# A change to a kernel

A Trainium2 kernel in raw Bass. Each change is traced through the code before it is run; then its result is given, and at the end why.

## The inputs

From the reference program:

~~~python
kernel_name = 'mk_perceiver_d1_seqx_r4_761e1c'
~~~

The reference program's inputs, by name, type and shape:

~~~text
x: float32 [2, 256, 256]
ctx_1024: float32 [2, 4096, 256]
L0_xattn_w_q: float32 [256, 256]
L0_xattn_w_kv: float32 [256, 32]
L0_xattn_w_concat: float32 [256, 256]
L0_attn_W_qkv: float32 [256, 3072]
L0_attn_b_qkv: float32 [3072]
L0_attn_W_out: float32 [1024, 256]
L0_attn_b_out: float32 [256]
L0_ffn_gate_w: float32 [16, 256]
L0_ffn_gate_bias: float32 [16]
L0_ffn_Wg: float32 [16, 128, 256]
L0_ffn_Wu: float32 [16, 128, 256]
L0_ffn_Wd: float32 [16, 256, 128]
L0_ffn_Ws_g: float32 [256, 256]
L0_ffn_Ws_u: float32 [256, 256]
L0_ffn_Ws_d: float32 [256, 256]
~~~

## The kernel

This version passes the check below. Parts that the changes do not touch are left out, as marked.

~~~python
from contextlib import ExitStack
import numpy as np
import concourse.bass as bass
from concourse import mybir
ALU = mybir.AluOpType
ACT = mybir.ActivationFunctionType
AX = mybir.AxisListType.X
F32 = mybir.dt.float32
BF16 = mybir.dt.bfloat16
I32 = mybir.dt.int32
P = 128
B, L, D = 2, 256, 256
S = 4096
T = B * L // P
KD = D // P
XH, XD = 16, 16
NP6 = 6
XK = NP6 * XD
MR = 3
KT = S // P
CW = 512
NCH = XH * L // CW
NBLK = CW // P
KC = S // 512
AHEAD = NBLK + 1
QUADS = KT // 4
# ... lines 27 to 29 left out
NPAIR = AH // 2
AQ = KD * 3 * P
E, I = 16, 128
NE = E + 2
EU = KD * 2 * P
NG, TG, TOPK = 4, 2, 4
EPS = 1e-5
RSQRT_MAGIC = float(0x5F3759DF)
# ... lines 38 to 43 stand in the diff
    def loop(self, turn, per):
        self.start, self.per, self.extra = self.n, per, turn * per
    def end(self, turns):
        assert self.n - self.start == self.per, (self.n - self.start, self.per)
        self.n += self.per * (turns - 1)
        self.extra = 0
    def step(self, ins):
        self.n += 1
        ins.then_inc(self.sem, 1)
        self.eng.wait_ge(self.sem, self.extra + self.n)
def build(nc, x, ctxT, w_q, w_kv, w_cat, w_qkv, b_qkv, w_out, b_out, gate_wT, gate_b, w_up, w_down, out):
    with ExitStack() as stack:
        def sb(name, shape, dt=F32):
            return stack.enter_context(nc.sbuf_tensor(name, shape, dt))
        def sem(name):
# ... lines 59 to 67 stand in the diff
        xs = sb("xs", [P, T, D])
        xn = sb("xn", [P, T, D])
        xnT = sb("xnT", [P, KD, B * L])
        st6 = sb("st6", [P, T, 6])
        mv = sb("mv", [P, T, 2])
        rv = sb("rv", [P, T])
        ry = sb("ry", [P, T])
        rt = sb("rt", [P, T])
        wq = sb("wq", [P, KD, D])
        wkv = sb("wkv", [P, KD, 2 * XD])
        wcat = sb("wcat", [P, KD, D])
# ... lines 79 to 85 stand in the diff
        qparts = sb("qparts", [XK + MR, B * XH * L], BF16)
# ... lines 87 to 94 stand in the diff
        oden = sb("oden", [P, NBLK])
        O = sb("O", [P, T, D])
        wA = [sb(f"wA{i}", [P, AQ]) for i in range(2)]
        wO = [sb(f"wO{i}", [P, D]) for i in range(2)]
        qz = [sb(f"qz{i}", [P, 2, B * L]) for i in range(2)]
        kTb = [sb(f"kTb{i}", [P, B * L]) for i in range(2)]
        vTb = sb("vTb", [P, B * L])
        vn = [sb(f"vn{i}", [P, T, P]) for i in range(2)]
# ... lines 103 to 107 left out
        bo2 = sb("bo2", [1, 2, D])
        one_row = sb("one_row", [1, P])
        wU = [sb(f"wU{i}", [P, EU]) for i in range(2)]
        wD = [sb(f"wD{i}", [P, D]) for i in range(2)]
        gwT = sb("gwT", [P, KD, E])
        gb = sb("gb", [P, E])
        cw = sb("cw", [P, T, NE])
        sp_ = Pb[:, 0:2, :].rearrange("p a (c k) -> p (a c) k", k=512)
        spT = Pb[:, 2, :].rearrange("p (a k) -> p a k", a=2)
        aT = [Pb[:, 3, 0:512], Pb[:, 3, 512:1024]]
        hsil = [Pb[:, 0, 0:512], Pb[:, 0, 512:1024]]
        hT = [Pb[:, 1, 0:512], Pb[:, 1, 512:1024]]
        x_in, wq_in, wkv_in = sem("x_in"), sem("wq_in"), sem("wkv_in")
        late_in = sem("late_in")
        ctx_in = [[sem(f"ctx_in{b}{s}") for s in range(2)] for b in range(B)]
        wA_in, wO_in, wU_in, wD_in = ([sem(f"{n}_in{i}") for i in range(2)] for n in ("wA", "wO", "wU", "wD"))
        out_done = sem("out_done")
# ... lines 125 to 133 stand in the diff
        acc_saved, accT_ps, accT_read = sem("acc_saved"), sem("accT_ps"), sem("accT_read")
        o_done, oT_ps, oT_done, y_ps = sem("o_done"), sem("oT_ps"), sem("oT_done"), sem("y_ps")
        proj_ps, q_moved, k_moved, v_moved = sem("proj_ps"), sem("q_moved"), sem("k_moved"), sem("v_moved")
        vn_ps, vn_done = sem("vn_ps"), sem("vn_done")
        s_ps, s_max, s_exp, s_norm = sem("s_ps"), sem("s_max"), sem("s_exp"), sem("s_norm")
        pT_ps, pT_done, av_ps, aT_done, ao_ps = sem("pT_ps"), sem("pT_done"), sem("av_ps"), sem("aT_done"), sem("ao_ps")
        wO_used = sem("wO_used")
# ... lines 141 to 152 stand in the diff
                    sp.dma_start(ctx[b][:, :, c], ctxT[b].rearrange("(k p) s -> p k s", p=P)[:, :, c]
                                 ).then_inc(ctx_in[b][s], 16)
            sp.dma_start(wcat[:], w_cat.rearrange("(k p) n -> p k n", p=P)).then_inc(late_in, 16)
            sp.dma_start(gwT[:], gate_wT.rearrange("(k p) n -> p k n", p=P)).then_inc(late_in, 16)
            def load(buf, src, n, landed):
                row = src[n] if isinstance(n, int) else src[bass.ds(n, 1)].rearrange("o p n -> (o p) n")
                sp.dma_start(buf[:], row).then_inc(landed, 16)
            for i in range(2):
# ... lines 161 to 165 left out
            sp.dma_start(bqkv[:], b_qkv).then_inc(late_in, 16)
            for j in range(2):
                sp.dma_start(bo2[:, j, :], b_out.rearrange("(o n) -> o n", o=1)).then_inc(late_in, 16)
            sp.dma_start(gb[:], gate_b.rearrange("(o n) -> o n", o=1).broadcast_to([P, E])
                         ).then_inc(late_in, 16)
            with sp.Fori(0, NPAIR // 2 - 1) as i:
                for par in range(2):
                    sp.wait_ge(proj_ps, i * 6 + (3 * par + 3))
                    load(wA[par], w_qkv, i * 2 + (par + 2), wA_in[par])
                    sp.wait_ge(wO_used, i * 2 + (par + 1))
                    load(wO[par], w_out, i * 2 + (par + 2), wO_in[par])
            with sp.Fori(0, NE // 2 - 1) as i:
                for par in range(2):
                    sp.wait_ge(up_ps, i * 2 + (par + 1))
                    load(wU[par], w_up, i * 2 + (par + 2), wU_in[par])
                    sp.wait_ge(down_ps, i * 2 + (par + 1))
                    load(wD[par], w_down, i * 2 + (par + 2), wD_in[par])
            sp.wait_ge(down_read, 2 * NE)
            sp.dma_start(out_dram, xs[:]).then_inc(out_done, 16)
            sp.wait_ge(out_done, 16)
        @block.gpsimd
        def _(pool):
            ch = Chain(pool, pool_chain)
            for m in (ident, identb):
                ch.step(nc.gpsimd.memset(m[:], 0.0))
                nc.gpsimd.affine_select(out=m[:], in_=m[:], compare_op=ALU.not_equal, fill=1.0, base=0,
                                        pattern=[[-1, P]], channel_multiplier=1).then_inc(ident_done, 1)
                pool.wait_ge(ident_done, 1 if m is ident else 2)
            for b in range(B):
                ch.step(nc.gpsimd.memset(V[b][:], 0.0))
# ... lines 196 to 204 stand in the diff
            def norm_T(n):
                pe.wait_ge(ln_done, n)
                for k in range(KD):
                    for t in range(T):
                        last = tr(half[k][:, t * P:(t + 1) * P], xn[:, t, k * P:(k + 1) * P], ident[:])
                last.then_inc(xnT_ps, 1)
            def kv_proj(b, s):
                n = 2 * b + s
                kv, nat = half[2], half[3]
                pe.wait_ge(ctx_in[b][s], 16)
                if n == 0:
                    pe.wait_ge(wkv_in, 16)
                if n >= 1:
                    pe.wait_ge(kvT_done, n)
                for k in range(KD):
                    for j in range(4):
                        c = s * (S // 2) + j * 512
# ... lines 222 to 257 stand in the diff
                pe.wait_ge(exp_done, n * 2 + 2)
                for j in range(4):
                    t = 4 * quad + j
                    last = mm(ACC[32 * j:32 * j + 32, :], V[b][:, t, :],
                              Pb[:, (2 * quad + j // 2) % 4, (j % 2) * 512:(j % 2) * 512 + 512],
                              start=(quad == 0), stop=(quad == QUADS - 1))
# ... lines 264 to 282 stand in the diff
                            t = 2 * u + j
                            last = mm(pairS[u % 2][:, j * 512:(j + 1) * 512],
# ... lines 285 to 291 stand in the diff
                        weighted(b, v - 1, g * QUADS + (v - 1))
# ... lines 293 to 348 stand in the diff
                with pe.Fori(0, NCH - 3) as i:
                    chunk(b, None, i + (b * NCH + 1))
                chunk(b, NCH - 2, b * NCH + NCH - 2)
                chunk(b, NCH - 1, b * NCH + NCH - 1)
            G = B * NCH
            weighted(B - 1, QUADS - 1, G * QUADS - 1)
            sums_T(G - 1)
            pe.wait_ge(o_done, B * NCH)
            for k in range(KD):
                for t in range(T):
                    last = tr(half[k][:, t * P:(t + 1) * P], O[:, t, k * P:(k + 1) * P], ident[:])
            last.then_inc(oT_ps, 1)
            pe.wait_ge(oT_done, 1)
            pe.wait_ge(late_in, 16 * 6)
            for t in range(T):
                for k in range(KD):
                    last = mm(half[2 + t // 2][:, (t % 2) * D:(t % 2 + 1) * D], xnT[:, k, t * P:(t + 1) * P],
                              wcat[:, k, :], start=(k == 0), stop=(k == KD - 1))
            last.then_inc(y_ps, 1)
            norm_T(2)
            PJ, SB, PTB, AOB, OUTB = [half[0], half[1]], [half[2], half[3]], XB[0], XB[1], [ACC, MISC]
            pe.wait_ge(xnT_done, 2)
            def proj(p, par, turn, which):
                if which == 0:
                    pe.wait_ge(wA_in[par], turn * 16 + 16)
                if not (isinstance(p, int) and p == 0 and which < 2):
                    pe.wait_ge(proj_free[which], p + (1 if which == 2 else 0))
                for k in range(KD):
                    c = (k * 3 + which) * P
                    last = mm(PJ_of(par, which), wA[par][:, c:c + P], xnT[:, k, :], start=(k == 0), stop=(k == KD - 1))
# ... lines 379 to 382 left out
            def v_rows(p, par):
                pe.wait_ge(v_moved, p + 1)
                for t in range(T):
                    last = tr(PJ_of(par, 2)[:, t * P:(t + 1) * P], vTb[:, t * P:(t + 1) * P], ident[:])
                last.then_inc(vn_ps, 1)
            def attn_scores(p, par, u):
# ... lines 389 to 394 left out
                for hf in range(2):
                    q0 = b * L + hf * P
# ... lines 397 to 467 left out
            for t in range(T):
                for k in range(KD):
                    last = mm(MISC[:, t * E:(t + 1) * E], xnT[:, k, t * P:(t + 1) * P], gwT[:, k, :],
                              start=(k == 0), stop=(k == KD - 1))
            last.then_inc(gate_ps, 1)
            GB, UB, DB = [half[0], half[1]], [half[2], half[3]], [XB[0], XB[1]]
            def up(e, par, turn):
                pe.wait_ge(wU_in[par], turn * 16 + 16)
                if not (isinstance(e, int) and e < 2):
                    pe.wait_ge(hT_done, e - 1)
                for w, dst in ((0, GB), (1, UB)):
                    for k in range(KD):
                        c = (k * 2 + w) * P
                        last = mm(dst[par], wU[par][:, c:c + P], xnT[:, k, :], start=(k == 0), stop=(k == KD - 1))
                last.then_inc(up_ps, 1)
            def down(e, par, turn):
                pe.wait_ge(wD_in[par], turn * 16 + 16)
                pe.wait_ge(hT_done, e + 1)
                for t in range(T):
                    if t % 2 == 0 and not (isinstance(e, int) and e == 0):
                        pe.wait_ge(down_read, e * 2 + (t // 2 - 1))
                    last = mm(DB[t // 2][:, (t % 2) * D:(t % 2 + 1) * D], hT[par][:, t * P:(t + 1) * P],
# ... lines 490 to 496 left out
            with pe.Fori(1, NE // 2 - 1) as i:
                up(i * 2 + 1, 1, i)
                down(i * 2, 0, i)
                up(i * 2 + 2, 0, i + 1)
                down(i * 2 + 1, 1, i)
            up(NE - 1, 1, NE // 2 - 1)
            down(NE - 2, 0, NE // 2 - 1)
            down(NE - 1, 1, NE // 2 - 1)
# ... lines 505 to 512 stand in the diff
            def kv_move(b, s):
                n = 2 * b + s
                act.wait_ge(kv_ps, n + 1)
# ... lines 516 to 530 stand in the diff
                    act.wait_ge(accT_ps, g)
                A(accS[:], ACC[:], ACT.Copy).then_inc(acc_saved, 1)
            def chunk(c, g):
                zero = isinstance(g, int) and g == 0
                for u in range(KT // 2):
# ... lines 536 to 562 stand in the diff
                    chunk(None, i + (b * NCH + 1))
                chunk(NCH - 2, b * NCH + NCH - 2)
                chunk(NCH - 1, b * NCH + NCH - 1)
            sums_move(B * NCH - 1)
            act.wait_ge(oT_ps, 1)
            A(xnT[:].rearrange("p k n -> p (k n)"), pairS[0][:], ACT.Copy).then_inc(oT_done, 1)
            norm_move(2)
            PJ, SB = [half[0], half[1]], [half[2], half[3]]
            def qkv_move(p, par):
                src = [PJ[(3 * par + w) % 2] for w in range(3)]
                bias = lambda w: bqkv[:, w, bass.ds(p, 1)]
                return src, bias
            def q_move(p, par):
                src, bias = qkv_move(p, par)
                act.wait_ge(proj_ps, p * 3 + 1)
                if not (isinstance(p, int) and p < 2):
                    act.wait_ge(s_ps, p * 4 - 4)
                for h in range(2):
                    r = slice(64 * h, 64 * h + 64)
                    last = A(qz[par][r, h, :], src[0][r, :], ACT.Identity, bias=bqkv[r, 0, bass.ds(p, 1)])
                last.then_inc(q_moved, 1)
            def v_move(p, par):
                src, bias = qkv_move(p, par)
                act.wait_ge(proj_ps, p * 3 + 3)
                if not (isinstance(p, int) and p < 1):
                    act.wait_ge(vn_ps, p)
                A(vTb[:], src[2], ACT.Identity, bias=bias(2)).then_inc(v_moved, 1)
            def exps(p, u):
                act.wait_ge(s_max, p * 4 + (u + 1))
                if not (isinstance(p, int) and p == 0):
                    act.wait_ge(pT_ps, p * 4 + (u - 3))
                for hf in range(2):
                    last = A(sp_[:, u, hf * L:(hf + 1) * L], SB[u % 2][:, hf * L:(hf + 1) * L], ACT.Exp,
                             bias=snb[:, u, hf:hf + 1], scale=1.0 / np.sqrt(AD), accum_out=sden[:, u, hf:hf + 1])
                last.then_inc(s_exp, 1)
            def pair(p, par, nxt):
# ... lines 599 to 609 left out
                A(aT[par], XB[1][:], ACT.Copy).then_inc(aT_done, 1)
            act.wait_ge(const_done, 1)
# ... lines 612 to 623 left out
            A(Pb[:, 3, 0:T * E], MISC[:, 0:T * E], ACT.Exp, scale=-1.0).then_inc(gate_exp, 1)
            GB = [half[0], half[1]]
            def silu(e, par):
                act.wait_ge(up_ps, e + 1)
                if not (isinstance(e, int) and e < 2):
                    act.wait_ge(hT_done, e - 1)
                A(hsil[par], GB[par], ACT.Silu).then_inc(sil_done, 1)
            silu(0, 0)
            silu(1, 1)
            with act.Fori(1, NE // 2) as i:
# ... lines 634 to 636 left out
        def _(dve):
            ch = Chain(dve, dve_chain)
            TT, TS, CP = nc.vector.tensor_tensor, nc.vector.tensor_scalar, nc.vector.tensor_copy
            STT = nc.vector.scalar_tensor_tensor
            def layer_norm():
                for t in range(T):
                    ins = nc.vector.bn_stats(st6[:, t, :], xs[:, t, :])
                ch.step(ins)
                for t in range(T):
                    ins = nc.vector.bn_aggr(mv[:, t, :], st6[:, t, :])
                ch.step(ins)
                ch.step(TS(rv[:], mv[:, :, 1], EPS, None, ALU.add))
                ch.step(TS(ry[:].bitcast(I32), rv[:].bitcast(I32), -0.5, RSQRT_MAGIC, ALU.mult, ALU.add))
                for _ in range(3):
                    ch.step(TT(rt[:], ry[:], ry[:], ALU.mult))
                    ch.step(STT(out=rt[:], in0=rt[:], scalar=-0.5, in1=rv[:], op0=ALU.mult, op1=ALU.mult))
                    ch.step(STT(out=ry[:], in0=rt[:], scalar=1.5, in1=ry[:], op0=ALU.add, op1=ALU.mult))
# ... lines 654 to 753 stand in the diff
                ins = TT(flat, half[2 + i], flat, ALU.add)
            ch.step(ins)
            layer_norm()
            PJ, SB = [half[0], half[1]], [half[2], half[3]]
            def k_move(p, par):
                dve.wait_ge(proj_ps, p * 3 + 2)
                if not (isinstance(p, int) and p < 2):
                    dve.wait_ge(s_ps, p * 4 - 4)
                TS(kTb[par][:], PJ[(3 * par + 1) % 2], bqkv[:, 1, bass.ds(p, 1)], None, ALU.add).then_inc(k_moved, 1)
            def v_rows(p, par):
                dve.wait_ge(vn_ps, p + 1)
                if not (isinstance(p, int) and p < 2):
                    dve.wait_ge(av_ps, p - 1)
                CP(vn[par][:].rearrange("p t n -> p (t n)"), PJ[(3 * par + 2) % 2]).then_inc(vn_done, 1)
            def row_max(p, u):
                dve.wait_ge(s_ps, p * 4 + (u + 1))
                ch.step(nc.vector.reduce_max(smx[:, u, :], SB[u % 2].rearrange("p (h k) -> p h k", h=2), AX))
                TS(snb[:, u, :], smx[:, u, :], -1.0 / np.sqrt(AD), None, ALU.mult).then_inc(s_max, 1)
            def normalize(p, u):
                dve.wait_ge(s_exp, p * 4 + (u + 1))
                ch.step(nc.vector.reciprocal(srd[:, u, :], sden[:, u, :]))
                for hf in range(2):
                    w = sp_[:, u, hf * L:(hf + 1) * L]
                    ins = TS(w, w, srd[:, u, hf:hf + 1], None, ALU.mult)
                ins.then_inc(s_norm, 1)
            def pT_move(p, u):
                dve.wait_ge(pT_ps, p * 4 + (u + 1))
                CP(spT[:, u % 2, :], XB[0][:]).then_inc(pT_done, 1)
            def pair(p, par, nxt):
                row_max(p, 0)
                row_max(p, 1)
# ... lines 785 to 811 left out
            for i, o in enumerate((ACC, MISC)):
                flat = xs[:].rearrange("p t d -> p (t d)")[:, i * 512:(i + 1) * 512]
                ins = TT(flat, o[:], flat, ALU.add)
# ... lines 815 to 838 left out
            def ranks(vals, n, pair_cmp, rank):
                cmp4 = pair_cmp.rearrange("p (t i j) -> p t i j", t=T, i=n)
                for i in range(n):
                    me = vals[:, :, i:i + 1]
                    if i:
                        ins = TT(cmp4[:, :, i, 0:i], vals[:, :, 0:i], me.broadcast_to([P, T, i]), ALU.is_ge)
                    ins = TT(cmp4[:, :, i, i:n], vals[:, :, i:n], me.broadcast_to([P, T, n - i]), ALU.is_gt)
# ... lines 846 to 861 left out
            den = Pb[:, 3, 464:468]
# ... lines 863 to 867 left out
            UB, DB = [half[2], half[3]], [XB[0], XB[1]]
            def hidden(e, par):
# ... lines 870 to 872 left out
                TT(hT[par], UB[par], hsil[par], ALU.mult).then_inc(hT_done, 1)
            def add_expert(e, cw_e):
                dve.wait_ge(down_ps, e + 1)
                for t in range(T):
                    ins = nc.vector.scalar_tensor_tensor(out=xs[:, t, :], in0=DB[t // 2][:, (t % 2) * D:(t % 2 + 1) * D],
                                                         scalar=cw[:, t, cw_e], in1=xs[:, t, :], op0=ALU.mult, op1=ALU.add)
                    if t % 2:
                        ins.then_inc(down_read, 1)
# ... lines 881 to 931 left out
~~~

## The check

Each version is built for the chip and then run in the instruction-level simulator with its race detector on. The run must end, and the outputs must be finite and agree with the reference within bounds. A version can fail by a data race, a semaphore race, a deadlock, NaN or inf, wrong values, a read of memory that it has not written, or a refusal by the build. The simulator fills memory that was never written with NaN and refuses most reads of bytes that still belong to an earlier tile.

## Change 1, to the kernel above

~~~diff
--- before.py
+++ after.py
@@ -38,6 +38,21 @@
 BIG = 3.0e38
 Q_PART = [1, 2, 1, 2, 3, 1]
 K_PART = [1, 1, 2, 2, 1, 3]
+NITEM = NBLK * KC
+ALL_ITEMS = B * NCH * NITEM
+def ring_plan():
+    turns = [*range(12), "sums", None, *range(12, 28), "rows", None, *range(28, NITEM)]
+    assert len(turns) % 3 == 0
+    plan = {}
+    for n, use in enumerate(turns):
+        back = n - 3
+        while turns[back % len(turns)] is None:
+            back -= 3
+        plan[use] = (n % 3, turns[back % len(turns)], int(back < 0))
+    return plan
+PLAN = ring_plan()
+def first_bank(w):
+    return (w - AHEAD * KC) % 3
 class Chain:
     def __init__(self, eng, sem):
         self.eng, self.sem, self.n, self.extra = eng, sem, 0, 0
@@ -59,9 +74,10 @@
             return stack.enter_context(nc.semaphore(name))
         bank = [stack.enter_context(nc.psum_tensor(f"bank{i}", [P, 512], F32)) for i in range(4)]
         pairS = [stack.enter_context(nc.psum_tensor(f"pairS{i}", [P, 1024], F32)) for i in range(2)]
-        XB = [bank[0], bank[1]]
         ACC = bank[2]
         MISC = bank[3]
+        RING = [bank[0], bank[1], MISC]
+        XB = [bank[0], bank[1]]
         half = [pairS[0][:, 0:512], pairS[0][:, 512:1024], pairS[1][:, 0:512], pairS[1][:, 512:1024]]
         ident = sb("ident", [P, P])
         identb = sb("identb", [P, P], BF16)
@@ -79,7 +95,9 @@
         ctx = [sb(f"ctx{b}", [P, KD, S]) for b in range(B)]
         kvT = sb("kvT", [P, 2, 512])
         kraw = sb("kraw", [P, KT // 2, XD])
-        res = sb("res", [P, 64 * XD])
+        qraw = sb("qraw", [P, 2 * XH, XD])
+        resv = sb("resv", [P, 2 * XH * XD])
+        resp = sb("resp", [P, 2 * XH * XD])
         kasm = sb("kasm", [P, KT // 2, XK], BF16)
         qasm = sb("qasm", [P, 2 * XH * 2, XK], BF16)
         kparts = [sb(f"kparts{b}", [XK + MR, S], BF16) for b in range(B)]
@@ -87,8 +105,8 @@
         V = [sb(f"V{b}", [P, KT, VW]) for b in range(B)]
         Pb = sb("Pb", [P, 4, 1024])
         mxp = sb("mxp", [P, NBLK, KC])
-        negm = sb("negm", [P, NBLK])
-        mres = sb("mres", [P, NBLK])
+        mmax = sb("mmax", [P, NBLK])
+        zero4 = sb("zero4", [P, NBLK])
         mparts = sb("mparts", [P, NBLK, MR], BF16)
         accS = sb("accS", [P, 512])
         osum = sb("osum", [P, NBLK, XD + 1])
@@ -125,9 +143,10 @@
         ident_done, const_done = sem("ident_done"), sem("const_done")
         dve_chain, act_chain, pool_chain = sem("dve_chain"), sem("act_chain"), sem("pool_chain")
         ln_done, xnT_ps, xnT_done = sem("ln_done"), sem("xnT_ps"), sem("xnT_done")
-        q_ps, q_asm, qt_ps, qt_done = sem("q_ps"), sem("q_asm"), sem("qt_ps"), sem("qt_done")
+        q_ps, qraw_done, q_asm0, q_asm1 = sem("q_ps"), sem("qraw_done"), sem("q_asm0"), sem("q_asm1")
         kv_ps, kvT_done, kn_ps, kn_read = sem("kv_ps"), sem("kvT_done"), sem("kn_ps"), sem("kn_read")
-        k_asm, kt_ps, kt_done = sem("k_asm"), sem("kt_ps"), sem("kt_done")
+        k_asm, tp_ps, tp_done = sem("k_asm"), sem("tp_ps"), sem("tp_done")
+        mmax_ready, osum_ready = sem("mmax_ready"), sem("osum_ready")
         xmax_ready, xmax_read = sem("xmax_ready"), sem("xmax_read")
         mparts_ready, mrows_ps, mrows_ready = sem("mparts_ready"), sem("mrows_ps"), sem("mrows_ready")
         scores_ready, exp_done, pv_done = sem("scores_ready"), sem("exp_done"), sem("pv_done")
@@ -141,12 +160,29 @@
         gate_ps, cw_done, gate_exp = sem("gate_ps"), sem("cw_done"), sem("gate_exp")
         up_ps, sil_done, hT_done, down_ps, down_read = (sem("up_ps"), sem("sil_done"), sem("hT_done"),
                                                         sem("down_ps"), sem("down_read"))
+        GROUPS = ["q0", "k0", "k1", "k2", "k3", "q1", "q2", "q3", "k4", "k5", "k6", "k7", "q4", "q5", "q6", "q7"]
+        K_GROUP = [GROUPS.index(f"k{2 * n}") for n in range(4)]
+        def split(TT, CP, ch, src, asm, res, n, part_of, view=None):
+            shape = view or (lambda ap: ap)
+            first = [part_of.index(i) for i in (1, 2, 3)]
+            grp = lambda i: asm[:, :, i * XD:(i + 1) * XD]
+            r = res[:, 0:n * XD].rearrange("p (n d) -> p n d", d=XD)
+            ch.step(CP(shape(grp(first[0])), src))
+            ch.step(TT(shape(r), src, shape(grp(first[0])), ALU.subtract))
+            ch.step(CP(grp(first[1]), r))
+            ins = TT(grp(first[2]), r, grp(first[1]), ALU.subtract)
+            for i, part in enumerate(part_of):
+                if i not in first and part < 3:
+                    ins = CP(grp(i), grp(first[part - 1]))
+            return ins
         x_dram = x.rearrange("b (t p) d -> p (b t) d", p=P)
         out_dram = out.rearrange("b (t p) d -> p (b t) d", p=P)
         block = stack.enter_context(nc.Block())
         @block.sync
         def _(sp):
             sp.dma_start(xs[:], x_dram).then_inc(x_in, 16)
+            sp.dma_start(wq[:], w_q.rearrange("(k p) n -> p k n", p=P)).then_inc(wq_in, 16)
+            sp.dma_start(wkv[:], w_kv.rearrange("(k p) n -> p k n", p=P)).then_inc(wkv_in, 16)
             for b in range(B):
                 for s in range(2):
                     c = slice(s * S // 2, (s + 1) * S // 2)
@@ -196,9 +232,51 @@
                 ch.step(nc.gpsimd.memset(V[b][:, :, XD:XD + 1], 1.0))
                 ch.step(nc.gpsimd.memset(kparts[b][XK:XK + MR, :], 1.0))
             ch.step(nc.gpsimd.memset(one_row[:], 1.0))
+            ch.step(nc.gpsimd.memset(zero4[:], 0.0))
             ch.step(nc.gpsimd.memset(cw[:, :, E:NE], 1.0))
             ch.step(nc.gpsimd.memset(qz[0][:], 0.0))
             nc.gpsimd.memset(qz[1][:], 0.0).then_inc(const_done, 1)
+            pool.wait_ge(const_done, 1)
+            TT, CP = nc.gpsimd.tensor_tensor, nc.gpsimd.tensor_copy
+            pool.wait_ge(qraw_done, 1)
+            split(TT, CP, ch, qraw[:], qasm[:, 2 * XH:4 * XH, :], resp, 2 * XH, Q_PART).then_inc(q_asm1, 1)
+            for n in (2, 3):
+                pool.wait_ge(kn_read, n + 1)
+                pool.wait_ge(tp_ps, K_GROUP[n - 1] + 2)
+                split(TT, CP, ch, kraw[:], kasm[:], resp, KT // 2, K_PART).then_inc(k_asm, 1)
+            def max_parts(n):
+                pool.wait_ge(mmax_ready, n + 1)
+                if not (isinstance(n, int) and n == 0):
+                    pool.wait_ge(mrows_ps, n)
+                ch.step(TT(mparts[:, :, 0], zero4[:], mmax[:], ALU.subtract))
+                ch.step(TT(mmax[:], mmax[:], mparts[:, :, 0], ALU.add))
+                ch.step(TT(mparts[:, :, 1], zero4[:], mmax[:], ALU.subtract))
+                ch.step(TT(mmax[:], mmax[:], mparts[:, :, 1], ALU.add))
+                TT(mparts[:, :, 2], zero4[:], mmax[:], ALU.subtract).then_inc(mparts_ready, 1)
+            def divide(b, c, g):
+                pool.wait_ge(osum_ready, g + 1)
+                src = osum[:].rearrange("p (h t) c -> p h t c", t=2)
+                den = oden[:].rearrange("p (h t o) -> p h t o", t=2, o=1)
+                dst = O[:, 2 * b:2 * b + 2, bass.ds(c * (2 * XD), 2 * XD)].rearrange("p t (h d) -> p h t d", h=2)
+                TT(dst, src[:, :, :, 0:XD], den.broadcast_to([P, 2, 2, XD]), ALU.mult
+                   ).then_inc(o_done, 1)
+            max_parts(0)
+            max_parts(1)
+            for b in range(B):
+                g = b * NCH
+                if b:
+                    divide(b - 1, NCH - 1, g - 1)
+                    max_parts(g + 1)
+                with pool.Fori(0, NCH - 3) as i:
+                    ch.loop(i, 4)
+                    divide(b, i, i + g)
+                    max_parts(i + (g + 2))
+                    ch.end(NCH - 3)
+                for c in (NCH - 2, NCH - 1):
+                    divide(b, c - 1, g + c - 1)
+                    if g + c + 1 < B * NCH:
+                        max_parts(g + c + 1)
+            divide(B - 1, NCH - 1, B * NCH - 1)
         @block.tensor
         def _(pe):
             mm, tr = nc.tensor.matmul, nc.tensor.transpose
@@ -222,36 +300,58 @@
                         last = mm(kv[32 * j:32 * j + 32, :], wkv[:, k, :], ctx[b][:, k, c:c + 512],
                                   start=(k == 0), stop=(k == KD - 1))
                 last.then_inc(kv_ps, 1)
+            def kv_rows(b, s):
+                n = 2 * b + s
                 pe.wait_ge(kvT_done, n + 1)
                 if n >= 1:
                     pe.wait_ge(kn_read, n)
                 for t in range(4):
-                    last = tr(nat[:, t * P:(t + 1) * P], kvT[:, n % 2, t * P:(t + 1) * P], ident[:])
+                    last = tr(half[3][:, t * P:(t + 1) * P], kvT[:, n % 2, t * P:(t + 1) * P], ident[:])
                 last.then_inc(kn_ps, 1)
-            def k_T(b, s):
-                n = 2 * b + s
-                pe.wait_ge(k_asm, n + 1)
-                for g in range(2):
-                    if n >= 1:
-                        pe.wait_ge(kt_done, 2 * n - 1 + g)
-                    for j in range(8):
-                        last = tr(half[g][:].bitcast(BF16)[0:XK, j * P:(j + 1) * P], kasm[:, 8 * g + j, :],
-                                  identb[:])
-                    last.then_inc(kt_ps, 1)
-            def max_scores(w0, b, q0, n, k0):
-                for j in range(n):
-                    pe.wait_ge(xmax_read, w0 + (j - 1))
-                    mm(XB[(k0 + j) % 2][:], qparts[0:XK, q0], kparts[b][0:XK, (k0 + j) * 512:(k0 + j + 1) * 512],
-                       start=True, stop=True).then_inc(xmax_ready, 1)
-            def max_rows(n):
+            def parts_T(name):
+                n, m = GROUPS.index(name), int(name[1])
+                if name[0] == "k":
+                    pe.wait_ge(k_asm, m // 2 + 1)
+                    src = lambda j: kasm[:, 8 * (m % 2) + j, :]
+                else:
+                    pe.wait_ge((q_asm0, q_asm1)[m // 4], 1)
+                    src = lambda j: qasm[:, 8 * m + j, :]
+                if n >= 2:
+                    pe.wait_ge(tp_done, n - 1)
+                for j in range(8):
+                    last = tr(half[n % 2].bitcast(BF16)[0:XK, j * P:(j + 1) * P], src(j), identb[:])
+                last.then_inc(tp_ps, 1)
+            def first_items(w0, w1):
+                for w in range(w0, w1):
+                    if w >= 3:
+                        pe.wait_ge(xmax_read, w - 2)
+                    blk, k = w // KC, w % KC
+                    mm(RING[first_bank(w)][:], qparts[0:XK, blk * P:(blk + 1) * P],
+                       kparts[0][0:XK, k * 512:(k + 1) * 512], start=True, stop=True).then_inc(xmax_ready, 1)
+            def ring_free(use, g):
+                _, before, back = PLAN[use]
+                n = g - back
+                if before == "sums":
+                    if not (isinstance(n, int) and n == 0):
+                        pe.wait_ge(accT_read, n)
+                elif before == "rows":
+                    pe.wait_ge(mrows_ready, n + 2)
+                else:
+                    count = n * NITEM + (AHEAD * KC + before + 1)
+                    pe.wait_ge(xmax_read, min(count, ALL_ITEMS) if isinstance(count, int) else count)
+            def max_item(j, g, b, c):
+                ahead = AHEAD + j // KC
+                if c is not None and c * NBLK + ahead >= NCH * NBLK:
+                    b = b + 1
+                if b < B:
+                    ring_free(j, g)
+                    k = j % KC
+                    mm(RING[PLAN[j][0]][:], qparts[0:XK, bass.ds(g * CW + ahead * P, P)],
+                       kparts[b][0:XK, k * 512:(k + 1) * 512], start=True, stop=True).then_inc(xmax_ready, 1)
+            def max_rows(n, dst):
                 pe.wait_ge(mparts_ready, n + 1)
-                if isinstance(n, int):
-                    if n >= 2:
-                        pe.wait_ge(accT_read, n - 1)
-                else:
-                    pe.wait_ge(accT_read, n - 1)
                 for i in range(NBLK):
-                    last = mm(MISC[XK:XK + MR, i * P:(i + 1) * P], mparts[:, i, :], identb[:],
+                    last = mm(dst[XK:XK + MR, i * P:(i + 1) * P], mparts[:, i, :], identb[:],
                               start=True, stop=True)
                 last.then_inc(mrows_ps, 1)
             def weighted(b, quad, n):
@@ -264,19 +364,13 @@
                 last.then_inc(pv_done, 1)
             def chunk(b, c, g):
                 cols = bass.ds(g * CW, CW)
-                first = g if isinstance(g, int) else 1
                 pe.wait_ge(mrows_ready, g + 1)
                 for v in range(QUADS):
                     if v == QUADS - 1 and not (isinstance(g, int) and g == B * NCH - 1):
-                        max_rows(g + 1)
-                    blk = g * NBLK + (AHEAD + v // 2)
-                    nb = b + 1 if (c is not None and c * NBLK + AHEAD + v // 2 >= NCH * NBLK) else b
-                    def items(j, n):
-                        if nb < B:
-                            max_scores(g * (NBLK * KC) + (AHEAD * KC + 4 * v + j), nb, bass.ds(blk * P, P), n,
-                                       4 * (v % 2) + j)
+                        ring_free("rows", g)
+                        max_rows(g + 1, RING[PLAN["rows"][0]])
                     for u in (2 * v, 2 * v + 1):
-                        items(u - 2 * v, 1)
+                        max_item(2 * v + u, g, b, c)
                         if not (isinstance(g, int) and g == 0 and u < 2):
                             pe.wait_ge(exp_done, g * 16 + (u - 1))
                         for j in range(2):
@@ -285,7 +379,8 @@
                                       kparts[b][:, t * P:(t + 1) * P], qparts[:, cols],
                                       start=True, stop=True)
                         last.then_inc(scores_ready, 1)
-                    items(2, 2)
+                    max_item(4 * v + 2, g, b, c)
+                    max_item(4 * v + 3, g, b, c)
                     if v >= 1:
                         if v == 1 and not (isinstance(g, int) and g == 0):
                             pe.wait_ge(acc_saved, g)
@@ -293,56 +388,60 @@
                     elif not (isinstance(g, int) and g == 0):
                         weighted(b if c != 0 else b - 1, QUADS - 1, g * QUADS - 1)
                     if v == 2 and not (isinstance(g, int) and g == 0):
+                        ring_free("sums", g)
                         sums_T(g - 1)
             def sums_T(g):
                 pe.wait_ge(acc_saved, g + 1)
-                if isinstance(g, int) and g == B * NCH - 1:
-                    pe.wait_ge(accT_read, g)
-                else:
-                    pe.wait_ge(mrows_ready, g + 2)
                 for i in range(NBLK):
-                    last = tr(MISC[:, i * P:(i + 1) * P], accS[:, i * P:(i + 1) * P], ident[:])
+                    last = tr(RING[PLAN["sums"][0]][:, i * P:(i + 1) * P], accS[:, i * P:(i + 1) * P], ident[:])
                 last.then_inc(accT_ps, 1)
             pe.wait_ge(ident_done, 2)
             norm_T(1)
             pe.wait_ge(xnT_done, 1)
             pe.wait_ge(wq_in, 16)
-            for t in range(T):
-                for k in range(KD):
-                    last = mm(XB[t // 2][:, (t % 2) * D:(t % 2 + 1) * D], xnT[:, k, t * P:(t + 1) * P],
-                              wq[:, k, :], start=(k == 0), stop=(k == KD - 1))
-            last.then_inc(q_ps, 1)
+            for b, dst in ((0, ACC), (1, bank[0])):
+                for t in range(2):
+                    for k in range(KD):
+                        tok = (2 * b + t) * P
+                        last = mm(dst[:, t * D:(t + 1) * D], xnT[:, k, tok:tok + P], wq[:, k, :],
+                                  start=(k == 0), stop=(k == KD - 1))
+                last.then_inc(q_ps, 1)
             kv_proj(0, 0)
-            for g in range(8):
-                pe.wait_ge(q_asm, min(g + 1, 2))
-                if g >= 2:
-                    pe.wait_ge(qt_done, g - 1)
-                for j in range(8):
-                    last = tr(XB[g % 2][:].bitcast(BF16)[0:XK, j * P:(j + 1) * P],
-                              qasm[:, 8 * g + j, :], identb[:])
-                last.then_inc(qt_ps, 1)
-            k_T(0, 0)
+            kv_rows(0, 0)
             kv_proj(0, 1)
-            k_T(0, 1)
-            pe.wait_ge(kt_done, 4)
-            pe.wait_ge(qt_done, 8)
-            for i in range(NBLK):
-                for h in range(2):
-                    w = KC * i + 4 * h
-                    if w == 0:
-                        for j in range(4):
-                            if j >= 2:
-                                pe.wait_ge(xmax_read, j - 1)
-                            mm(XB[j % 2][:], qparts[0:XK, 0:P], kparts[0][0:XK, j * 512:(j + 1) * 512],
-                               start=True, stop=True).then_inc(xmax_ready, 1)
-                    else:
-                        max_scores(w, 0, slice(i * P, (i + 1) * P), 4, 4 * h)
-            for s in range(2):
-                kv_proj(1, s)
-                k_T(1, s)
-            max_rows(0)
-            max_scores(KC * NBLK, 0, slice(NBLK * P, AHEAD * P), KC, 0)
-            pe.wait_ge(kt_done, 8)
+            parts_T("q0")
+            parts_T("k0")
+            parts_T("k1")
+            kv_rows(0, 1)
+            pe.wait_ge(tp_done, GROUPS.index("k1") + 1)
+            pe.wait_ge(qraw_done, 1)
+            first_items(0, 4)
+            parts_T("k2")
+            parts_T("k3")
+            pe.wait_ge(tp_done, GROUPS.index("k3") + 1)
+            first_items(4, 7)
+            parts_T("q1")
+            first_items(7, 10)
+            parts_T("q2")
+            first_items(10, 13)
+            parts_T("q3")
+            kv_proj(1, 0)
+            first_items(13, 17)
+            kv_rows(1, 0)
+            first_items(17, 20)
+            parts_T("k4")
+            first_items(20, 23)
+            parts_T("k5")
+            kv_proj(1, 1)
+            first_items(23, 26)
+            kv_rows(1, 1)
+            first_items(26, 32)
+            first_items(32, 35)
+            max_rows(0, ACC)
+            first_items(35, AHEAD * KC)
+            for name in ("k6", "k7", "q4", "q5", "q6", "q7"):
+                parts_T(name)
+            pe.wait_ge(tp_done, len(GROUPS))
             pe.wait_ge(const_done, 1)
             for b in range(B):
                 chunk(b, 0, b * NCH)
@@ -505,8 +604,6 @@
         @block.scalar
         def _(act):
             A = nc.scalar.activation
-            act.dma_start(wq[:], w_q.rearrange("(k p) n -> p k n", p=P)).then_inc(wq_in, 16)
-            act.dma_start(wkv[:], w_kv.rearrange("(k p) n -> p k n", p=P)).then_inc(wkv_in, 16)
             def norm_move(n):
                 act.wait_ge(xnT_ps, n)
                 A(xnT[:].rearrange("p k n -> p (k n)"), pairS[0][:], ACT.Copy).then_inc(xnT_done, 1)
@@ -516,15 +613,24 @@
                 if n >= 2:
                     act.wait_ge(kn_ps, n - 1)
                 A(kvT[:, n % 2, :], half[2], ACT.Copy).then_inc(kvT_done, 1)
-            def k_rows(b, s):
+            def kv_rows(b, s):
                 n = 2 * b + s
-                for g in range(2):
-                    act.wait_ge(kt_ps, 2 * n + g + 1)
-                    c = s * (S // 2) + g * 1024
-                    A(kparts[b][0:XK, c:c + 1024], half[g].bitcast(BF16)[0:XK, :], ACT.Copy).then_inc(kt_done, 1)
-            def max_move(n):
+                act.wait_ge(kn_ps, n + 1)
+                act.wait_ge(k_asm, n)
+                nat = half[3].rearrange("p (t j c) -> p j t c", t=4, j=4)
+                A(V[b][:, s * 16:(s + 1) * 16, 0:XD].rearrange("p (j t) c -> p j t c", t=4),
+                  nat[:, :, :, XD:2 * XD], ACT.Copy)
+                A(kraw[:].rearrange("p (j t) c -> p j t c", t=4), nat[:, :, :, 0:XD], ACT.Copy).then_inc(kn_read, 1)
+            def parts_move(*names):
+                for name in names:
+                    n, m = GROUPS.index(name), int(name[1])
+                    act.wait_ge(tp_ps, n + 1)
+                    dst = kparts[m // 4][0:XK, (m % 4) * 1024:(m % 4 + 1) * 1024] if name[0] == "k" else \
+                        qparts[0:XK, m * 1024:(m + 1) * 1024]
+                    A(dst, half[n % 2].bitcast(BF16)[0:XK, :], ACT.Copy).then_inc(tp_done, 1)
+            def max_move(n, src):
                 act.wait_ge(mrows_ps, n + 1)
-                A(qparts[XK:XK + MR, bass.ds(n * CW, CW)], MISC[XK:XK + MR, :], ACT.Copy).then_inc(mrows_ready, 1)
+                A(qparts[XK:XK + MR, bass.ds(n * CW, CW)], src[XK:XK + MR, :], ACT.Copy).then_inc(mrows_ready, 1)
             def sums_move(g):
                 act.wait_ge(pv_done, g * QUADS + QUADS)
                 if not (isinstance(g, int) and g == 0):
@@ -536,27 +642,26 @@
                     if u == 2 and not zero:
                         sums_move(g - 1)
                     if u == KT // 2 - 2 and not (isinstance(g, int) and g == B * NCH - 1):
-                        max_move(g + 1)
+                        max_move(g + 1, RING[PLAN["rows"][0]])
                     act.wait_ge(scores_ready, g * 16 + (u + 1))
                     if u % 2 == 0 and not (zero and u < 4):
                         act.wait_ge(pv_done, g * QUADS + (u // 2 - 1))
                     A(Pb[:, u % 4, :], pairS[u % 2][:], ACT.Exp, scale=1.0 / np.sqrt(XD)).then_inc(exp_done, 1)
             norm_move(1)
+            act.wait_ge(q_ps, 2)
+            A(qraw[:].rearrange("p (h t) d -> p h t d", t=2),
+              bank[0][:].rearrange("p (t h d) -> p h t d", t=2, h=XH), ACT.Copy).then_inc(qraw_done, 1)
             kv_move(0, 0)
-            for g in range(8):
-                if g % 2:
-                    continue
-                act.wait_ge(qt_ps, g + 1)
-                if g:
-                    act.wait_ge(qt_done, g)
-                A(qparts[0:XK, g * 1024:(g + 1) * 1024], XB[g % 2][:].bitcast(BF16)[0:XK, :], ACT.Copy).then_inc(qt_done, 1)
-            k_rows(0, 0)
             kv_move(0, 1)
-            k_rows(0, 1)
-            for s in range(2):
-                kv_move(1, s)
-                k_rows(1, s)
-            max_move(0)
+            parts_move("q0", "k0", "k1", "k2", "k3", "q1", "q2", "q3")
+            kv_move(1, 0)
+            act.wait_ge(const_done, 1)
+            kv_rows(1, 0)
+            parts_move("k4", "k5")
+            kv_move(1, 1)
+            kv_rows(1, 1)
+            max_move(0, ACC)
+            parts_move("k6", "k7", "q4", "q5", "q6", "q7")
             for b in range(B):
                 chunk(0, b * NCH)
                 with act.Fori(0, NCH - 3) as i:
@@ -654,100 +759,68 @@
                 for t in range(T):
                     ins = TS(xn[:, t, :], xs[:, t, :], mv[:, t, 0:1], ry[:, t:t + 1], ALU.subtract, ALU.mult)
                 ins.then_inc(ln_done, 1)
-            def split(src, asm, n, part_of):
-                first = [part_of.index(i) for i in (1, 2, 3)]
-                grp = lambda i: asm[:, :, i * XD:(i + 1) * XD]
-                r = res[:, 0:n * XD].rearrange("p (n d) -> p n d", d=XD)
-                ch.step(CP(grp(first[0]), src))
-                ch.step(TT(r, src, grp(first[0]), ALU.subtract))
-                ch.step(CP(grp(first[1]), r))
-                ins = TT(grp(first[2]), r, grp(first[1]), ALU.subtract)
-                for i, part in enumerate(part_of):
-                    if i not in first:
-                        ins = CP(grp(i), grp(first[part - 1]))
-                return ins
             def kv_rows(b, s):
                 n = 2 * b + s
                 dve.wait_ge(kn_ps, n + 1)
-                if n:
-                    dve.wait_ge(kt_ps, 2 * n)
                 nat = half[3].rearrange("p (t j c) -> p j t c", t=4, j=4)
                 tiles = V[b][:, s * 16:(s + 1) * 16, :].rearrange("p (j t) c -> p j t c", t=4)
-                CP(tiles[:, :, :, 0:XD], nat[:, :, :, XD:2 * XD])
-                ins = CP(kraw[:].rearrange("p (j t) c -> p j t c", t=4), nat[:, :, :, 0:XD])
-                ins.then_inc(kn_read, 1)
+                CP(kraw[:].rearrange("p (j t) c -> p j t c", t=4), nat[:, :, :, 0:XD])
+                CP(tiles[:, :, :, 0:XD], nat[:, :, :, XD:2 * XD]).then_inc(kn_read, 1)
                 dve.wait_ge(kn_read, n + 1)
-                split(kraw[:], kasm[:], KT // 2, K_PART).then_inc(k_asm, 1)
-            def max_items(n, w0, slot, k0):
-                for j in range(n):
-                    dve.wait_ge(xmax_ready, w0 + (j + 1))
-                    nc.vector.reduce_max(mxp[:, slot, k0 + j:k0 + j + 1], XB[j % 2][:], AX).then_inc(xmax_read, 1)
-            def max_parts(n, w):
+                if n:
+                    dve.wait_ge(tp_ps, K_GROUP[n - 1] + 2)
+                split(TT, CP, ch, kraw[:], kasm[:], resv, KT // 2, K_PART).then_inc(k_asm, 1)
+            def row_max(dst, src):
+                nc.vector.reduce_max(dst, src[:], AX).then_inc(xmax_read, 1)
+            def first_items(w0, w1):
+                for w in range(w0, w1):
+                    dve.wait_ge(xmax_ready, w + 1)
+                    row_max(mxp[:, (w // KC) % NBLK, w % KC:w % KC + 1], RING[first_bank(w)])
+            def max_item(j, g, c):
+                ahead = AHEAD + j // KC
+                if g is None or not isinstance(g, int) or g * NBLK + ahead < B * NCH * NBLK:
+                    dve.wait_ge(xmax_ready, g * NITEM + (AHEAD * KC + j + 1))
+                    row_max(mxp[:, ahead % NBLK, j % KC:j % KC + 1], RING[PLAN[j][0]])
+            def block_max(n, w):
                 dve.wait_ge(xmax_read, w)
                 if not (isinstance(n, int) and n == 0):
-                    dve.wait_ge(mrows_ps, n)
-                ch.step(nc.vector.reduce_max(mres[:], mxp[:], AX))
-                ch.step(TS(negm[:], mres[:], -1.0, None, ALU.mult))
-                ch.step(CP(mparts[:, :, 0], negm[:]))
-                ch.step(TT(mres[:], negm[:], mparts[:, :, 0], ALU.subtract))
-                ch.step(CP(mparts[:, :, 1], mres[:]))
-                TT(mparts[:, :, 2], mres[:], mparts[:, :, 1], ALU.subtract).then_inc(mparts_ready, 1)
-            def sums_rows(b, c, g):
+                    dve.wait_ge(mparts_ready, n)
+                nc.vector.reduce_max(mmax[:], mxp[:], AX).then_inc(mmax_ready, 1)
+                dve.wait_ge(mmax_ready, n + 1)
+            def sums_rows(g):
                 dve.wait_ge(accT_ps, g + 1)
                 if not (isinstance(g, int) and g == 0):
                     dve.wait_ge(o_done, g)
-                ins = nc.vector.reduce_sum(osum[:], MISC[:].rearrange("p (i k c) -> p i c k", i=NBLK, k=4)[:, :, 0:XD + 1, :], AX)
-                ins.then_inc(accT_read, 1)
+                sums = RING[PLAN["sums"][0]][:].rearrange("p (i k c) -> p i c k", i=NBLK, k=4)
+                nc.vector.reduce_sum(osum[:], sums[:, :, 0:XD + 1, :], AX).then_inc(accT_read, 1)
                 dve.wait_ge(accT_read, g + 1)
-                ch.step(nc.vector.reciprocal(oden[:], osum[:, :, XD]))
-                for i in range(NBLK):
-                    ins = TS(O[:, 2 * b + i % 2, bass.ds(c * (2 * XD) + (i // 2) * XD, XD)], osum[:, i, 0:XD],
-                             oden[:, i:i + 1], None, ALU.mult)
-                ins.then_inc(o_done, 1)
-            def chunk(b, c, g):
+                nc.vector.reciprocal(oden[:], osum[:, :, XD]).then_inc(osum_ready, 1)
+            def chunk(g):
                 for v in range(QUADS):
-                    static = c is not None and isinstance(c, int)
-                    nb = b + 1 if (static and c * NBLK + AHEAD + v // 2 >= NCH * NBLK) else b
-                    if nb < B:
-                        max_items(4, g * (NBLK * KC) + (AHEAD * KC + 4 * v), (AHEAD + v // 2) % NBLK, 4 * (v % 2))
-                    if v == 3 and not (isinstance(g, int) and g == 0):
-                        if static and c == 0:
-                            sums_rows(b - 1, NCH - 1, g - 1)
-                        else:
-                            sums_rows(b, c - 1, g - 1)
+                    for j in range(4):
+                        max_item(4 * v + j, g, None)
+                    if v == 2 and not (isinstance(g, int) and g == 0):
+                        sums_rows(g - 1)
                     if v == 5 and not (isinstance(g, int) and g == B * NCH - 1):
-                        max_parts(g + 1, g * (NBLK * KC) + (AHEAD * KC + 24))
+                        block_max(g + 1, g * NITEM + (AHEAD * KC + 24))
             dve.wait_ge(x_in, 16)
             layer_norm()
             dve.wait_ge(q_ps, 1)
-            for b in range(B):
-                src = XB[b][:].rearrange("p (t h d) -> p h t d", t=2, h=XH)
-                ins = CP(Pb[:, b, 0:512].rearrange("p (h t d) -> p h t d", t=2, d=XD), src)
-                ch.step(ins)
-                split(Pb[:, b, 0:512].rearrange("p (n d) -> p n d", d=XD), qasm[:, 32 * b:32 * b + 32, :], 32,
-                      Q_PART).then_inc(q_asm, 1)
-            for g in range(1, 8, 2):
-                dve.wait_ge(qt_ps, g + 1)
-                dve.wait_ge(qt_done, g)
-                CP(qparts[0:XK, g * 1024:(g + 1) * 1024], XB[g % 2][:].bitcast(BF16)[0:XK, :]).then_inc(qt_done, 1)
+            split(TT, CP, ch, ACC[:].rearrange("p (t h d) -> p h t d", t=2, h=XH), qasm[:, 0:2 * XH, :], resv,
+                  2 * XH, Q_PART, view=lambda ap: ap.rearrange("p (h t) d -> p h t d", t=2)).then_inc(q_asm0, 1)
             dve.wait_ge(const_done, 1)
             kv_rows(0, 0)
             kv_rows(0, 1)
-            for i in range(NBLK):
-                max_items(KC, KC * i, i, 0)
-            max_parts(0, KC * NBLK)
-            kv_rows(1, 0)
-            kv_rows(1, 1)
-            max_items(KC, KC * NBLK, 0, 0)
+            first_items(0, NBLK * KC)
+            block_max(0, NBLK * KC)
+            first_items(NBLK * KC, AHEAD * KC)
             for b in range(B):
-                chunk(b, 0, b * NCH)
+                chunk(b * NCH)
                 with dve.Fori(0, NCH - 3) as i:
-                    ch.loop(i, 6)
-                    chunk(b, i + 1, i + (b * NCH + 1))
-                    ch.end(NCH - 3)
-                chunk(b, NCH - 2, b * NCH + NCH - 2)
-                chunk(b, NCH - 1, b * NCH + NCH - 1)
-            sums_rows(B - 1, NCH - 1, B * NCH - 1)
+                    chunk(i + (b * NCH + 1))
+                chunk(b * NCH + NCH - 2)
+                chunk(b * NCH + NCH - 1)
+            sums_rows(B * NCH - 1)
             dve.wait_ge(y_ps, 1)
             for i in range(2):
                 flat = xs[:].rearrange("p t d -> p (t d)")[:, i * 512:(i + 1) * 512]
~~~

### Trace

1. The diff, hunk by hunk:
 - Constants: `NITEM`=32, `ALL_ITEMS`=512, `ring_plan`, `first_bank`.
 - PSUM: `RING = [bank0, bank1, MISC]`.
 - SBUF: `res` becomes `qraw`, `resv`, `resp`; `negm`/`mres` become `mmax`/`zero4`.
 - Semaphores: `qraw_done`, `q_asm0/1`, `tp_ps/done`, `mmax_ready`, `osum_ready`.
 - Shared `split`; the wq/wkv DMAs move to SP.
 - Pool: memset of `zero4`, the batch-1 q split, k splits 2 and 3, `max_parts`, `divide`.
 - PE: `kv_rows`, `parts_T`, `first_items`, `ring_free`, `max_item`, `max_rows(n, dst)`; `sums_T` loses its waits; new prologue.
 - ACT: `qraw` copy, `kv_rows` for batch 1, all `parts_move`, `max_move` with a source.
 - DVE: `first_items`, `max_item`, `block_max`, shorter `sums_rows`.

2. Ring plan. Positions 0..11 are items 0..11, 12 is "sums", 13 None, 14..29 items 12..27, 30 "rows", 31 None, 32..35 items 28..31: 36 turns. Sums and rows both fall in bank 0. Predecessors: item 0 → item 29 of the previous chunk, sums → item 9, item 13 → sums, item 14 → item 10 (skipping None), rows → item 25, item 29 → rows, item 30 → item 26. PE order: items 0..11, then `sums_T` at v==2, items 12..27, rows at the start of v==7, items 28..31. The order agrees with the plan.

3. Join with the prologue. `first_bank(37)` = -3 % 3 = 0, and item 0 of g=0 waits for 1*(-32)+40+29+1 = 38 reads, that is w=37. Correct. `first_bank(0)` = 2, w=1 is bank 0, whose q data ACT must have read: `pe.wait_ge(qraw_done, 1)` covers that.

4. At g=0 item 13 skips its wait on `accT_read`. Is bank 0's item 9 still being read? Item 12, issued before it, waited for 40+11+1=52 reads, which includes item 9. Safe.

5. Prologue data. q groups are 1024 columns; blocks 0..4 use columns 0..639, all in q0. Items 0..3 use k0 and k1, awaited by `tp_done` >= 3; items 4..7 follow `tp_done` >= 5. `kasm` reuse: `K_GROUP` = [1,3,8,10], so n=1 waits `tp_ps` >= 3, n=2 waits 5, n=3 waits 10, each just past the second k group. ACT's two V/kraw copies read half[3] before `kn_read`; the next PE rows wait `kn_read`.

6. Shared increments. `kn_read` comes from DVE for 1, 2 and from ACT for 3, 4; ACT first waits `k_asm` >= 2, which DVE raises after both. `k_asm` 3, 4 come from Pool after `kn_read` 3, 4. No wait can be met by the wrong increment. V[1] is complete before use: PE's k6 waits `k_asm` 4, and Pool got there through `kn_read` 4.

7. Prologue deadlock test. DVE's `kv_rows(0,1)` needs `tp_ps` 3, issued by PE before `first_items`. `block_max(0, 32)` needs 32 reads. PE's w=34 needs 32 reads, then `max_rows(0, ACC)` needs Pool's `max_parts(0)`, whose k split n=3 needs `kn_read` 4 and `tp_ps` 10, both already behind PE's k5 and `kv_rows(1,1)`. It advances. ACC was read by the DVE q split, awaited through `q_asm0`; chunk 0's `mrows_ready` 1 protects ACC before `weighted`.

8. Pool operands. All are SBUF, `qraw`, `kraw`, `mmax` and `osum` among them. The Trainium skill's PSUM page forbids PSUM for GpSimd, and none is used. Consecutive dependent instructions go through `ch.step`. The signs of `max_parts` work: part 0 = -hi, remainder mmax-hi, then again. Steps per trip: 4, as in `ch.loop(i, 4)`. Sequence: `max_parts` 0,1; 2..6 in the loop; 7,8; 9; 10..14; 15. `divide` 0..15 each once, and `sums_rows(g)` at v=2 precedes `block_max(g+2)` at v=5, so Pool's order does not block.

9. Middle chunk, g=3. Item 13 waits `accT_read` >= 3, which DVE reaches in `sums_rows(2)`. Item 29 waits `mrows_ready` >= 5, raised by `max_move(4)`. Rows wait 3*32+66=162 reads. `mmax` is rewritten after `mparts_ready` 4, `osum` after `o_done`. Sound.

10. Last chunks. Chunk 14 (c=6) issues items 0..23 only; the `min` with 512 keeps the rows wait reachable. Chunk 15 issues no items. Its `ring_free("sums", 15)` gives 512, and bank 0's rows for 15 were read, by `pe.wait_ge(mrows_ready, g + 1)` = 16. `sums_T(14)` is safe there.

11. The epilogue is `weighted(B - 1, ...)`, then `sums_T(G - 1)`. In every chunk `sums_T` follows a `ring_free` and the next bank 0 item waits on `accT_read`. Here neither occurs: no `ring_free` is called, and chunk 15 has no item 13. `sums_T(15)` writes bank 0 with transposes. Who last used it? `sums_T(14)`, read by DVE's `sums_rows(14)`, which raises `accT_read` to 15. The removed lines held exactly `pe.wait_ge(accT_read, g)` for g == B*NCH-1.

12. Does an indirect chain order the read? PE's waits after `sums_T(14)` are `exp_done` and `acc_saved` 16. ACT's `exp_done` waits only `scores_ready` and `pv_done`. `sums_move(15)` waits `pv_done` and `accT_ps` 15, all raised by PE; `max_move` is skipped at g=15. Nothing on ACT waits for DVE or Pool. PE's `o_done` 16 comes after the transposes. So the DVE read of bank 0 and the PE write of bank 0 have no ordering edge on any schedule. The PSUM page asks for a semaphore guard per bank × quadrant between engines.

13. Space: `res` 4096 bytes goes, 6144 come in, small tiles cancel. The printed tiles (with VW=32, implied by the 32-row ACC output) add to about 209,500 bytes against about 212,800; lines 103 to 107 are left out, holding the rest. No overflow is shown.

14. Weighing: startup, ring, Pool chain and loops hold up. The one fault is the unguarded final `sums_T(15)` over bank 0 against `reduce_sum` of `sums_rows(14)`. In time DVE would normally have finished long before, so the values would likely be right, but a race detector looking for ordering should report it. The forecast is a data race in PSUM bank 0.

Verdict before the run: it fails with a data race (chance of passing: 13 in 100).

### Result

The version failed with a data race.

~~~text
PsumBankConflict: PSUM bank conflict (core 0): PE WRITE(bank0) and the earlier DVE READ(bank0) both use PSUM bank 0, partitions 0-31, and nothing orders them: the earlier instruction is DVE instruction #605 and engine PE is only synchronized with DVE instructions through #604.
Prior Instruction I-4649 : DVE TensorReduce wait:S[o_done]>=14 out=[dt.float32@osum_set:[[68, 128], [1, 68]]] in=[dt.float32@bank0_set:[[512, 128], [128, 4], [1, 17], [32, 4]]] op=AluOpType.add axis=AxisListType.X  update:S[accT_read]++1
Current Instruction I-2341 :  PE Matmult wait:S[acc_saved]>=16 out=[dt.float32@bank0_set:[[512, 128], [1, 128]]] in=[dt.float32@ident_set:[[128, 128], [1, 128]], dt.float32@accS_set:[[512, 128], [1, 128]]] start_tensor_calc=True stop_tensor_calc=True is_transpose=True tile_size=(128, 128) tile_position=(0, 0) 
~~~

## Trying a fix

Step 11 found it: PE I-2341, waiting only `acc_saved` >= 16, is `sums_T(15)`; DVE I-4649, instruction #605, is `sums_rows(14)`, and PE is synchronized through #604. The epilogue must wait for `accT_read` 15; no other printed `sums_T` call lacks a guard.

~~~diff
--- before.py
+++ after.py
@@ -452,4 +452,5 @@
             G = B * NCH
             weighted(B - 1, QUADS - 1, G * QUADS - 1)
+            pe.wait_ge(accT_read, G - 1)
             sums_T(G - 1)
             pe.wait_ge(o_done, B * NCH)
~~~

`sums_rows(14)` raises `accT_read` to 15 on the read itself, so the wait orders PE's write after it. DVE needs only `accT_ps` 15 and `o_done` 14 for that, both owed to earlier work, so no deadlock arises. Only DVE raises this semaphore, and no memory is added. The conflict came in the last sums of this phase; later bank 0 writes follow `o_done` 16. A hidden later fault is the remaining risk, and a small one. Chance of passing: 90 in 100.

The patched version passed the check.

The run confirms that one wait at the epilogue removes the only conflict the check met; it was not run on a chip. The patch cures the fault: `accT_read` at 15 is raised by the DVE read itself, and the wait asks for the same count as the removed `pe.wait_ge(accT_read, g)` did at g = 15. The ring, the Pool chain and the new startup all stay. The ring and startup hunks passed together, so none is proven alone.

## Why change 1 failed

The deciding rule is the Trainium skill's PSUM page: TensorE and VectorE accesses to one bank and quadrant need a semaphore between them. Before the change, `pe.wait_ge(accT_read, g)` in `sums_T` supplied it for the last chunk. By that page an overlap on a chip is a collision error, and the colliding read mostly gets wrong data; whether the two accesses would overlap on a chip is not shown.

The trace in hindsight. The forecast was right. Steps 11 and 12 decided it.

Step 11 is false in "In every chunk `sums_T` follows a `ring_free` and the next bank 0 item waits on `accT_read`": chunk 0 has no `sums_T`, and chunk 15 has no item 13. It holds for chunks 1 to 14. Step 1 is too broad in "`sums_T` loses its waits": it loses the waits on `accT_read` and `mrows_ready` and keeps `pe.wait_ge(acc_saved, g + 1)`.

The counts 38, 52, 162, 512 and the 36 turns recompute.

Step 13 left open the lines not printed and took `VW` = 32 from the 32-row ACC output; the result settles that the version built. The patched version's pass supports the steps on the ring, the Pool chain and the startup, under the simulator only.

To carry over. When a PSUM buffer's reuse waits move from a helper into a ring plan, check each call of the helper outside the ring, above all the last one after the loop, for a wait that orders it, directly or through a chain of other waits, after the previous read of that bank.
